# A change to a kernel

A Trainium2 kernel in raw Bass. Each change is traced through the code before it is run; then its result is given, and at the end why.

## The inputs

From the reference program:

~~~python
kernel_name = 'mk_flamingo_gated_d2_seqx_r4_d0e684'
~~~

The reference program's inputs, by name, type and shape:

~~~text
x: float32 [16, 100, 256]
ctx_1024: float32 [16, 361, 256]
g_xattn: float32 [2]
g_ffn: float32 [2]
L0_xattn_in_proj_weight: float32 [768, 256]
L0_xattn_in_proj_bias: float32 [768]
L0_xattn_out_proj_weight: float32 [256, 256]
L0_xattn_out_proj_bias: float32 [256]
L0_xattn_lambda_q1: float32 [8]
L0_xattn_lambda_k1: float32 [8]
L0_xattn_lambda_q2: float32 [8]
L0_xattn_lambda_k2: float32 [8]
L0_ffn_Wq: float32 [16, 16, 256]
L0_ffn_bq: float32 [16, 16]
L0_ffn_Wk: float32 [16, 16, 256]
L0_ffn_bk: float32 [16, 16]
L0_ffn_Wv: float32 [16, 16, 256]
L0_ffn_bv: float32 [16, 16]
L0_ffn_We: float32 [8, 256, 256]
L0_ffn_be: float32 [8, 256]
L0_ffn_Wsw: float32 [8, 256]
L0_ffn_bsw: float32 [8]
L0_ffn_gamma: float32 [256]
L0_ffn_beta: float32 [256]
L1_xattn_W: float32 [256, 512]
L1_xattn_b: float32 [256]
L1_ffn_Wr: float32 [256, 8]
L1_ffn_W1: float32 [8, 256, 384]
L1_ffn_W2: float32 [8, 384, 256]
L1_ffn_W3: float32 [8, 256, 384]
~~~

## The kernel

This version passes the check below. Parts that the changes do not touch are left out, as marked.

~~~python
from contextlib import ExitStack
import math
import concourse.bass as bass
from concourse import mybir
F32 = mybir.dt.float32
BF16 = mybir.dt.bfloat16
ALU = mybir.AluOpType
ACT = mybir.ActivationFunctionType
AX = mybir.AxisListType
B, T, D = 16, 100, 256
S = 361
H, HD = 16, 16
SUB = HD // 2
KC = D // 128
SC = 3
SP_ = SC * 128
SCALING = 1.0 / math.sqrt(SUB)
LAMBDA_INIT = 0.8 - 0.6 * math.exp(-0.3 * 0)
EPS = 1e-5
RING = 3
BRING = 4
K_PARTS = (0, 0, 0, 1, 1, 2)
Q_PARTS = (0, 1, 2, 0, 1, 0)
G = len(K_PARTS)
E = 8
CAP = int(1.2 * B * T / E)
# ... lines 27 to 29 left out
ROWS = 16 * G
def batch(off, i=None, stride=3):
    return (i, off, stride)
def later(n, d):
    return (n[0], n[1] + d, n[2])
def count(n, per, extra):
    return n[1] * per + extra if n[0] is None else n[0] * (n[2] * per) + (n[1] * per + extra)
def slot(n, ring=3):
    return n[1] % ring
# ... lines 39 to 41 left out
def uses_value(n, per, ring=None):
    return (uses(n, ring) + 1) * per
def exists(n, total=16):
    return n[0] is not None or 0 <= n[1] < total
def at(n, width=1):
    if n[0] is None:
        return slice(n[1] * width, n[1] * width + width)
    return bass.ds(n[0] * (n[2] * width) + n[1] * width, width)
def at_batch(tensor, n):
    return tensor[:, n[1], :] if n[0] is None else tensor[:, at(n), :].rearrange("p b d -> p (b d)")
def wait(eng, sem, value):
    if not isinstance(value, int) or value > 0:
        eng.wait_ge(sem, value)
def waits(eng, settled, *pairs):
    if all(isinstance(v, int) for _, v in pairs):
        for sem, value in pairs:
            wait(eng, sem, value)
        return
    values = [(sem, v if isinstance(v, int) else eng.snap(eng.to_reg(v))) for sem, v in pairs]
    eng.wait_ge(*settled)
    for sem, value in values:
        wait(eng, sem, value)
def schedule(eng, body, first, last, rolled=2, stride=3, turns=4):
    for n in range(first, rolled):
        body(batch(n, stride=stride))
    with eng.Fori(0, turns) as i:
        for u in range(stride):
            body(batch(rolled + u, i, stride))
    for n in range(rolled + stride * turns, last + 1):
        body(batch(n, stride=stride))
def cross_attention(nc, x, ctxT, w, X1, pooled, prefetch, prefetched, consts):
    with ExitStack() as ctx:
        sb = lambda name, shape, dt=F32: ctx.enter_context(nc.sbuf_tensor("a_" + name, shape, dt))
        ps = lambda name: ctx.enter_context(nc.psum_tensor("a_" + name, [128, 512], F32))
        sem = lambda name: nc.alloc_semaphore("a_" + name)
# ... lines 77 to 86 stand in the diff
        gate, tgate = sb("gate", [128, 1]), sb("tgate", [128, 1])
        coef = sb("coef", [128, 4, 4])
        xin = ring("xin", [T, D])
        ctxs = ring("ctx", [128, KC, S])
        Kst = ring("Kst", [ROWS + 2, H, SP_], BF16)
        Qst = ring("Qst", [ROWS + 2, H, 2 * T], BF16)
        V = ring("V", [128, SC, H, 32])
        mx = ring("mx", [T, 2 * H])
# ... lines 95 to 98 left out
        qf = sb("qf", [128, KC, 2, T])
# ... lines 100 to 102 left out
        mrow = [sb(f"mrow{a}", [H, 2, T], BF16) for a in range(2)]
        probs = [sb(f"probs{k}", [128, 4 * T]) for k in range(6)]
        O = sb("O", [128, 4, 2 * T])
# ... lines 106 to 115 stand in the diff
        kst_in = [sem(f"kst_in{s}") for s in range(RING)]
        qst_in = [sem(f"qst_in{s}") for s in range(RING)]
        mrow_in = [[sem(f"mrow_in{a}{s}") for s in range(RING)] for a in range(2)]
        ln_steps, rstd_ok, xn_ok = sem("ln_steps"), sem("rstd_ok"), sem("xn_ok")
        csum_ok = sem("csum_ok")
        qsplit, ksplit = sem("qsplit"), sem("ksplit")
        m_filled, m_reduced = sem("m_filled"), sem("m_reduced")
        e_filled, e_done = sem("e_filled"), sem("e_done")
        av_done, o_ok = sem("av_done"), sem("o_ok")
# ... lines 125 to 128 left out
        TURNS = [("f0", -1), ("f1", -1), ("p0", 2), ("p1", 2), ("p2", 2), ("f2", -1), ("p3", 2),
                 ("f3", -1), ("p4", 2), ("mA", 1), ("p5", 2), ("p6", 2), ("mB", 1)]
        NAMES = [u for u, _ in TURNS]
        filled = {u: sem("filled_" + u) for u in NAMES}
        taken = {u: sem("taken_" + u) for u in NAMES}
        bank = {u: pX[k % 2] for k, u in enumerate(NAMES)}
        def free_bank(eng, n, u):
            k = NAMES.index(u)
            before = [(n, *t) for t in TURNS[:k]][::-1] + [(later(n, -1), *t) for t in TURNS][::-1]
            for m, name, d in before:
# ... lines 139 to 159 stand in the diff
                nF, nM, nP, nL = later(n, -1), later(n, 1), later(n, 2), later(n, 3)
                if exists(nL):
                    load(nL)
                if exists(nF):
                    sp.dma_start(xres[slot(nF)][:], x[at(nF)]).then_inc(res_in[slot(nF)], 16)
# ... lines 165 to 171 left out
                if exists(nP):
                    waits(sp, loaded, (ksplit, count(nP, 4, 4)))
                    for g in range(G):
                        sp.dma_start(Kst[slot(nP)][16 * g:16 * g + 16, :, 0:S], kpart[:, K_PARTS[g]]).then_inc(kst_in[slot(nP)], 16)
                if exists(nM):
                    rows(nM, 1)
            def rows(n, a):
# ... lines 179 to 185 stand in the diff
                sp.dma_start(dst, src).then_inc(prefetched, 16)
            schedule(sp, body, 0, B, rolled=1)
            sp.wait_ge(part_ok, 2)
            sp.dma_start(pooled_dram, part[:]).then_inc(part_out, 16)
# ... lines 190 to 206 stand in the diff
                src = full[:].rearrange("p c s t -> p c (s t)") if full is qf else full[:]
                pool.tensor_copy(part[:, 0], src).then_inc(steps, 1)
                pool.wait_ge(steps, count(n, 4, 1))
                pool.tensor_tensor(rem[:], src, part[:, 0], ALU.subtract).then_inc(steps, 1)
                waits(pool, started, (steps, count(n, 4, 2)))
                pool.tensor_copy(part[:, 1], rem[:]).then_inc(steps, 1)
                pool.wait_ge(steps, count(n, 4, 3))
                pool.tensor_tensor(part[:, 2], rem[:], part[:, 1], ALU.subtract).then_inc(steps, 1)
            def body(n):
                nF, nP = later(n, -1), later(n, 2)
                if exists(nP):
# ... lines 218 to 223 stand in the diff
                    split(nP, qf, qrem, qpart, qsplit, taken["p1"], qst_in)
                    split(nP, kf, krem, kpart, ksplit, taken["p3"], kst_in)
            schedule(pool, body, -2, B)
        AT = dict(f0=0, f1=2, p0=3, p1=5, p2=7, f2=8, p3=9, f3=11, p4=12, mA=15, p5=16, p6=18, mB=24)
# ... lines 228 to 234 stand in the diff
                    return
                free_bank(pe, n, u)
# ... lines 237 to 271 left out
                elif u == "f3":
                    pe.wait_ge(taken["f2"], count(stage, 1, 1))
                    for c in range(KC):
                        mm = pe.matmul(X[0:T, 0:D], attnT[:, c, :], Wo[:, c, :], start=(c == 0), stop=(c == KC - 1))
# ... lines 276 to 281 stand in the diff
                for j in range(2):
                    h = 4 * q + 2 * half + j
                    mm = pe.matmul(pE[k % 2][:, 2 * T * j:2 * T * (j + 1)], Kst[slot(n)][:, h, 128 * c:128 * (c + 1)],
                                   Qst[slot(n)][:, h, :], start=True, stop=True)
                mm.then_inc(e_filled, 1)
            def m_tile(n, j):
# ... lines 288 to 305 stand in the diff
            def body(n):
                for k in range(24):
# ... lines 308 to 315 left out
                        if AT[u] == k:
                            use(n, u)
# ... lines 318 to 325 stand in the diff
                mm = pe.matmul(pM[0][0:B, 0:D], csum[:, c, :], W2[:, c, :], start=(c == 0), stop=(c == KC - 1))
# ... lines 327 to 333 stand in the diff
            dve.wait_ge(lam_exp, 1)
            dve.tensor_tensor(lam[:], lame[:, 1:2], lame[:, 0:1], ALU.subtract).then_inc(lam_ok, 1)
            dve.wait_ge(lam_ok, 1)
            dve.tensor_scalar(lam[:], lam[:], -LAMBDA_INIT, 1.0 - LAMBDA_INIT, ALU.add, ALU.mult).then_inc(lam_ok, 1)
            dve.memset(coef[:], 1.0 - LAMBDA_INIT).then_inc(coef_ok, 1)
            dve.wait_ge(lam_ok, 2)
            dve.wait_ge(coef_ok, 1)
            dve.tensor_scalar(coef[:, 1:4:2, :], coef[:, 1:4:2, :], 0.0, lam[:, 0:1], ALU.mult, ALU.add).then_inc(coef_ok, 1)
# ... lines 342 to 348 stand in the diff
                dve.bn_stats(stats[:], xin[s][:]).then_inc(ln_steps, 1)
                waits(dve, loaded, (ln_steps, count(n, 3, 1)))
# ... lines 351 to 357 left out
            def take(n, u):
# ... lines 359 to 363 left out
                if u == "p1":
                    wait(dve, qsplit, count(stage, 4, 0))
                    for s in range(2):
                        r = slice(64 * s, 64 * s + 64)
# ... lines 368 to 379 stand in the diff
                    if exists(m):
                        dve.wait_ge(mrow_in[a][slot(m)], uses_value(m, 32))
                    dve.tensor_scalar(mrow[a][:, 0, :], X[0:16, 0:T], -1.0, None, ALU.mult).then_inc(msplit[a], 1)
                    dve.wait_ge(msplit[a], count(stage, 1, 1))
                    dve.scalar_tensor_tensor(mrow[a][:, 1, :], X[0:16, 0:T], -1.0, mrow[a][:, 0, :], ALU.mult, ALU.subtract).then_inc(taken[u], 1)
# ... lines 385 to 396 left out
                elif u == "f3":
                    dve.wait_ge(resb_ok, count(stage, 1, 1))
                    dve.scalar_tensor_tensor(at_batch(X1, stage), X[0:T, 0:D], tgate[0:T, 0:1], xres[slot(stage)][:], ALU.mult, ALU.add).then_inc(taken[u], 1)
            def body(n):
                nM, nP = later(n, 1), later(n, 2)
# ... lines 402 to 421 stand in the diff
            dve.wait_ge(part_ok, 1)
# ... lines 423 to 428 stand in the diff
            act.wait_ge(weights_in, 16 * 7)
            def take(n, u):
                stage = later(n, dict(TURNS)[u])
# ... lines 432 to 435 left out
                if u == "p0":
                    wait(act, filled["p1"], count(stage, 1, 0))
                    act.activation(xnT[:].rearrange("p c t -> p (c t)"), X[:, 0:KC * T], ACT.Copy).then_inc(taken[u], 1)
                elif u in ("p2", "p3"):
                    m = int(u[1]) - 2
# ... lines 441 to 456 stand in the diff
                        if k >= 8 and k % 6 == 2:
                            sums_out(n, k // 6 - 1)
                        act.wait_ge(e_filled, count(n, 24, k + 1))
                        wait(act, av_done, count(n, 12, (k - 6) // 2 + 1))
# ... lines 461 to 479 stand in the diff
            for name, value in starts.items():
                pool.memset(c[name][:], value).then_inc(made, 1)
            pool.wait_ge(made, len(starts))
# ... lines 483 to 495 left out
            pool.tensor_copy(c["numbers"][:], whole[:]).then_inc(made, 1)
            pool.wait_ge(made, len(starts) + len(selects) + 2)
        @block.scalar
        def _(act):
            act.dma_start(c["tgates"][:], gates.partition_broadcast(128)).then_inc(gates_in, 16)
# ... lines 501 to 514 stand in the diff
    bslot = lambda n: slot(n, BRING)
    with ExitStack() as ctx:
        sb = lambda name, shape, dt=F32: ctx.enter_context(nc.sbuf_tensor("b_" + name, shape, dt))
        ps = lambda name: ctx.enter_context(nc.psum_tensor("b_" + name, [128, 512], F32))
        sem = lambda name: nc.alloc_semaphore("b_" + name)
        ring = lambda name, shape, dt=F32: [sb(f"{name}{s}", shape, dt) for s in range(BRING)]
        ident, identb, neg_half = consts["ident"], consts["identb"], consts["neg_half"]
        far_s, far_t = consts["far_s"], consts["far_t"]
        behind, floor = consts["behind"], consts["floor"]
        Wq, Wk, Wv, Wr, qkb, vb, rb = (W[n_] for n_ in ("wq", "wk", "wv", "wr", "qkb", "vb", "rb"))
        Kst = ring("Kst", [ROWS + 3, H, T], BF16)
        Qst = ring("Qst", [ROWS + 3, H, T], BF16)
        V = ring("V", [T, H, 32])
        mxr = ring("mxr", [T, H])
        mx = ring("mx", [T, H])
# ... lines 530 to 533 left out
        part = sb("part", [128, 3, 2 * KC, T], BF16)
        mrow, mrem = sb("mrow", [H, 3, T], BF16), sb("mrem", [H, T])
        probs = [sb(f"probs{k}", [T, 4 * T]) for k in range(4)]
        O = sb("O", [128, 4, T])
        expm = sb("expm", [T, H])
        later_sum, total = sb("later_sum", [T, H, HD + 1]), sb("total", [T, H, HD + 1])
# ... lines 540 to 546 stand in the diff
        ln_steps, rstd_ok, xn_ok = sem("ln_steps"), sem("rstd_ok"), sem("xn_ok")
        split_steps = sem("split_steps")
        m_filled, m_reduced, m_floored, m_steps = sem("m_filled"), sem("m_reduced"), sem("m_floored"), sem("m_steps")
        e_filled, e_done, av_done, o_ok = sem("e_filled"), sem("e_done"), sem("av_done"), sem("o_ok")
        expm_ok, f_steps, hid_kept = sem("expm_ok"), sem("f_steps"), sem("hid_kept")
        TURNS = [("f1", -1), ("f0", -1), ("p0", 3), ("p1", 3), ("mA", 1), ("f2", -1), ("p2", 3), ("f3", -1)]
        NAMES = [u for u, _ in TURNS]
        filled = {u: sem("filled_" + u) for u in NAMES}
        taken = {u: sem("taken_" + u) for u in NAMES}
        bank = {u: pX[k % 2] for k, u in enumerate(NAMES)}
        def free_bank(eng, n, u):
            k = NAMES.index(u)
            before = [(n, *t) for t in TURNS[:k]][::-1] + [(later(n, -1), *t) for t in TURNS][::-1]
            for m, name, d in before:
                if bank[name] is bank[u] and exists(later(m, d)):
                    wait(eng, taken[name], count(later(m, d), 1, 1))
                    return
        block = ctx.enter_context(nc.Block())
# ... lines 565 to 570 stand in the diff
                    waits(sp, loaded, (m_steps, count(nM, 3, 3)))
                    for r in range(3):
                        sp.dma_start(Qst[bslot(nM)][ROWS + r:ROWS + r + 1, :, :], mrow[:, r, :]).then_inc(mrow_in[bslot(nM)], 16)
                if exists(nP):
                    waits(sp, loaded, (e_filled, count(nP, 4, 4 * (1 - BRING))), (split_steps, count(nP, 4, 4)))
                    for g in range(G):
                        sp.dma_start(Qst[bslot(nP)][16 * g:16 * g + 16, :, :], part[:, Q_PARTS[g], 0:KC]).then_inc(qst_in[bslot(nP)], 16)
                        sp.dma_start(Kst[bslot(nP)][16 * g:16 * g + 16, :, :], part[:, K_PARTS[g], KC:2 * KC]).then_inc(kst_in[bslot(nP)], 16)
# ... lines 579 to 585 stand in the diff
                    pool.wait_ge(consts_ok, k)
                pool.memset(out, value).then_inc(consts_ok, 1)
            started = (consts_ok, len(inits))
            pool.wait_ge(*started)
            def body(n):
                nF, nP = later(n, -1), later(n, 3)
                if exists(nP):
                    pool.wait_ge(ln_steps, count(nP, 3, 3))
                    pool.tensor_tensor(rstd[:], ve[:], neg_half[0:T, :], ALU.pow).then_inc(rstd_ok, 1)
                if exists(nF):
                    waits(pool, started, (f_steps, count(nF, 4, 4)))
                    pool.tensor_copy(at_batch(HID, nF), hid[:]).then_inc(hid_kept, 1)
                if exists(nP):
                    for k in range(2):
                        pool.wait_ge(split_steps, count(nP, 4, 2 * k + 1))
                        out = part[:, 2] if k else rem[:]
                        pool.tensor_tensor(out, rem[:] if k else qk[:], part[:, k], ALU.subtract).then_inc(split_steps, 1)
            schedule(pool, body, -3, B, **run)
# ... lines 604 to 610 stand in the diff
                    return
                free_bank(pe, n, u)
# ... lines 613 to 645 left out
            def m_tile(n, k):
                if k == 0:
                    pe.wait_ge(qst_in[bslot(n)], uses_value(n, 16 * G))
                    pe.wait_ge(kst_in[bslot(n)], uses_value(n, 16 * G))
                wait(pe, m_reduced, count(n, 4, k - 1))
                pe.matmul(pM[k % 2][0:T, 0:4 * T], identb[0:T, 0:T], far_s[:], start=True, stop=True)
                for j in range(4):
                    mm = pe.matmul(pM[k % 2][0:T, T * j:T * (j + 1)], Qst[bslot(n)][0:ROWS, 4 * k + j, :],
# ... lines 654 to 659 stand in the diff
                pe.matmul(pE[k % 2][0:T, 0:4 * T], identb[0:T, 0:T], far_t[:], start=True, stop=True)
                for j in range(4):
# ... lines 662 to 674 left out
            def body(n):
                for step in ("m0 m1 f1 f0 m2 m3 p0 e0 p1 mA e1 f2 a0 p2 e2 a1 f3 e3 a2 a3").split():
                    k = int(step[1]) if step != "mA" else None
                    if step in NAMES:
                        use(n, step)
                    elif step[0] == "m":
                        if exists(later(n, 1)):
                            m_tile(later(n, 1), k)
                    elif exists(n):
                        (e_tile if step[0] == "e" else av)(n, k)
            schedule(pe, body, -3, B, **run)
        @block.vector
# ... lines 687 to 693 stand in the diff
                dve.bn_aggr(mv[:], stats[:]).then_inc(ln_steps, 1)
                dve.wait_ge(ln_steps, count(n, 3, 2))
# ... lines 696 to 744 left out
            def body(n):
                nM, nP = later(n, 1), later(n, 3)
# ... lines 747 to 770 left out
        def _(act):
# ... lines 772 to 793 left out
            def body(n):
                nF, nP = later(n, -1), later(n, 3)
# ... lines 796 to 833 left out
def running_count(dve, link, totals, bufs):
    a, b = bufs
    link(dve.memset(a[:, 0:1, :], 0.0))
    link(dve.tensor_copy(a[:, 1:B, :], totals[:, 0:B - 1, :]))
    for d in (1, 2, 4, 8):
# ... lines 839 to 845 stand in the diff
        ps = lambda name: ctx.enter_context(nc.psum_tensor("r_" + name, [128, 512], F32))
        sem = lambda name: nc.alloc_semaphore("r_" + name)
# ... lines 848 to 866 left out
        block = ctx.enter_context(nc.Block())
        @block.sync
        def _(sp):
            sp.dma_start(We[:], w["we"]).then_inc(we_in, 16)
            sp.dma_start(be[:].rearrange("p e d -> p (e d)"), w["be"].partition_broadcast(128)).then_inc(we_in, 16)
            sp.wait_ge(sent, 16 * B)
            ready = (sent, 16 * B)
            def body(n):
                nL = later(n, 2)
                if exists(nL, BLOCKS):
                    waits(sp, ready, (turned, count(nL, 1, -3)))
                    sp.dma_start(xs[slot(nL, 4)][:], table[at(nL, HALF), :]).then_inc(xs_in[slot(nL, 4)], 16)
                if exists(n, BLOCKS):
                    waits(sp, ready, (ys_ok, count(n, 1, 1)))
                    sp.dma_start(done_table[at(n, HALF), :], ys[slot(n, 2)][:]).then_inc(y_out[slot(n, 2)], 16)
            schedule(sp, body, **run)
            for h in range(2):
                sp.wait_ge(y_out[h], 16 * E)
        @block.scalar
        def _(act):
            act.wait_ge(diff_ok, 1)
            act.activation(expd[:], diff[:], ACT.Exp).then_inc(exp_ok, 1)
            def body(n):
                nL = later(n, 1)
                if exists(nL, BLOCKS):
                    act.wait_ge(turned, count(nL, 1, 1))
                    wait(act, y_ok, count(nL, 1, -1))
                    act.activation(xT[slot(nL, 2)][:].rearrange("p c t -> p (c t)"), pT[slot(nL, 2)][:, 0:KC * HALF], ACT.Copy).then_inc(xT_ok, 1)
            schedule(act, body, **run)
        @block.tensor
        def _(pe):
# ... lines 898 to 921 left out
        def _(dve):
# ... lines 923 to 952 left out
            def body(n):
                if exists(n, BLOCKS):
                    dve.wait_ge(y_ok, count(n, 1, 1))
                    m = later(n, -2)
                    if exists(m, BLOCKS):
                        dve.wait_ge(y_out[slot(m, 2)], uses_value(m, 16, 2))
                    e = uses(n, 2)
                    dve.tensor_tensor(ys[slot(n, 2)][:], pY[slot(n, 2)][0:HALF, 0:D],
                                      be[0:HALF].rearrange("p e f -> p (e f)")[:, bass.ds(e * D, D)], ALU.add).then_inc(ys_ok, 1)
            schedule(dve, body, **run)
# ... lines 963 to 969 stand in the diff
def middle(nc, W, X, EMB, HID, RL, weight_kept, pooled_dram, done_table, from_row, consts):
    with ExitStack() as ctx:
        sb = lambda name, shape, dt=F32: ctx.enter_context(nc.sbuf_tensor("m_" + name, shape, dt))
        ps = lambda name: ctx.enter_context(nc.psum_tensor("m_" + name, [128, 512], F32))
        sem = lambda name: nc.alloc_semaphore("m_" + name)
        pair = lambda make, name, *shape: [make(f"{name}{h}", *shape) for h in range(2)]
        tg, neg_half, ident = consts["tgates"], consts["neg_half"], consts["ident"]
# ... lines 977 to 987 left out
        STEPS = dict(A=4, B=5, D=4)
# ... lines 989 to 992 left out
        block = ctx.enter_context(nc.Block())
# ... lines 994 to 997 left out
        def _(sp):
            sp.dma_start(pooled[:].rearrange("p b d -> p (b d)"), pooled_dram.rearrange("b d -> (b d)").partition_broadcast(T)).then_inc(part_in, 16)
        @block.gpsimd
        def _(pool):
# ... lines 1002 to 1054 left out
            def body(n):
                turn(n, "C")
                turn(n, "R")
                multiply(n, "C")
                multiply(n, "R")
# ... lines 1060 to 1071 left out
            def body(n):
                turned_rows(n, "C")
                turned_rows(n, "R")
                m = at_stage(n, "R")
                if m:
                    waits(act, ready, (xn_ok["R"], count(m, 1, 1)))
                    act.activation(at_batch(EMB, m), xn["R"][slot(m, 2)][:], ACT.Copy).then_inc(kept, 1)
# ... lines 1079 to 1110 left out
                    step(m, "B", 1, lambda: dve.scalar_tensor_tensor(at_batch(X, m), temp[s][:], rstd["A"][s][:, 0:1], at_batch(X, m), ALU.mult, ALU.add))
# ... lines 1112 to 1153 left out
def second_mixture(nc, w, Ws, X, EMB, HID, RL, table, done_table, out, consts):
    U32, I32 = mybir.dt.uint32, mybir.dt.int32
    W13, W2s, ws_in, ws_value = Ws
    with ExitStack() as ctx:
        sb = lambda name, shape, dt=F32: ctx.enter_context(nc.sbuf_tensor("t_" + name, shape, dt))
        ps = lambda name: ctx.enter_context(nc.psum_tensor("t_" + name, [128, 512], F32))
        sem = lambda name: nc.alloc_semaphore("t_" + name)
# ... lines 1161 to 1165 left out
        work, masked, both, rank = (sb(n_, [T, B, E]) for n_ in ("work", "masked", "both", "rank"))
# ... lines 1167 to 1174 left out
        rows = [sb(f"rows{k}", [T, B], U32) for k in range(2)]
# ... lines 1176 to 1183 left out
        sent, summed, out_done = sem("sent"), sem("summed"), sem("out_done")
# ... lines 1185 to 1190 left out
        block = ctx.enter_context(nc.Block())
# ... lines 1192 to 1195 left out
            def body(n):
                nL, nY = later(n, 2), later(n, -1)
                if exists(nL, NB):
                    waits(sp, ready, (turned, count(nL, 1, -3)))
                    sp.dma_start(xs[slot(nL, 4)][:], table[at(nL, 128), :]).then_inc(xs_in[slot(nL, 4)], 16)
                if exists(nY, NB):
                    waits(sp, ready, (ys_ok, count(nY, 1, 1)))
                    sp.dma_start(done_table[at(nY, 128), :], ys[slot(nY, 2)][:]).then_inc(y_out[slot(nY, 2)], 16)
# ... lines 1204 to 1209 left out
        def _(pool):
            pool.wait_ge(rows_ok, 2)
            for b in range(B):
                for k in range(2):
                    pool.indirect_dma_start(table, bass.IndirectOffsetOnAxis(ap=rows[k][:, b:b + 1], axis=0), EMB[:, b, :], None,
                                            bounds_check=NB * 128 - 1, oob_is_err=False).then_inc(sent, 16)
            pool.wait_ge(sent, 16 * 2 * B)
            for h in range(2):
                pool.wait_ge(y_out[h], 16 * NB // 2)
            for b in range(B):
                for k, to in enumerate((HID, EMB)):
                    pool.indirect_dma_start(to[:, b, :], None, done_table, bass.IndirectOffsetOnAxis(ap=rows[k][:, b:b + 1], axis=0)).then_inc(got[b // 4], 16)
# ... lines 1222 to 1289 left out
        def _(dve):
# ... lines 1291 to 1329 left out
            def body(n):
# ... lines 1331 to 1337 left out
                if exists(nY, NB):
                    s, m = slot(nY, 2), later(nY, -2)
                    pairs = [(y_ok, count(nY, 1, 1))]
# ... lines 1341 to 1351 left out
def build(nc, a, out):
    with ExitStack() as ctx:
        sb = lambda name, shape, dt=F32: ctx.enter_context(nc.sbuf_tensor(name, shape, dt))
        dram = lambda name, shape: nc.dram_tensor(name, shape, F32, kind="Internal").ap()
        table0, done0 = dram("table0", [E * CAP, D]), dram("done0", [E * CAP, D])
        table1, done1 = dram("table1", [E1_BLOCKS * 128, D]), dram("done1", [E1_BLOCKS * 128, D])
        pooled_dram = dram("pooled_context", [B, D])
        X, EMB, HID = sb("X", [T, B, D]), sb("EMB", [T, B, D]), sb("HID", [T, B, D])
        RL, weight_kept = sb("RL", [T, B, E]), sb("weight_kept", [T, B])
        from_row = sb("from_row", [T, B], mybir.dt.uint32)
        W = {name: sb(name, shape) for name, shape in dict(
            b_wq=[128, KC, D], b_wk=[128, KC, D], b_wv=[128, KC, D], b_wr=[128, KC, E], b_qkb=[128, 2 * KC], b_vb=[128, D],
# ... lines 1364 to 1371 stand in the diff
            cross_attention(nc, a["x"], a["ctxT"], group("a_"), X, (W["m_w2"], W["m_b1"], pooled_dram), prefetch, prefetched, consts)
        W13, W2s = sb("W13", [128, E, 2, KC, HID2]), sb("W2s", [128, E, HID2 // 128, D])
        ws_in = nc.alloc_semaphore("ws_in")
        with nc.Block() as block:
            @block.sync
            def _(sp):
                sp.dma_start(W13[:], a["w13"]).then_inc(ws_in, 16)
# ... lines 1379 to 1385 stand in the diff
    import numpy as np
    i = {k: np.asarray(v) for k, v in inputs.items()}
# ... lines 1388 to 1390 left out
    def columns(v):
        return np.ascontiguousarray(v.reshape(-1, 128).T)
    win, bin_ = i["L0_xattn_in_proj_weight"], i["L0_xattn_in_proj_bias"]
    flat = lambda k: i["L0_ffn_" + k].reshape(D, D)
    W = i["L1_xattn_W"]
    up = np.stack([i["L1_ffn_W1"], i["L1_ffn_W3"]], axis=1)
    out = {
        "x": i["x"], "ctxT": i["ctx_1024"].reshape(B, S, KC, 128).transpose(0, 3, 2, 1),
# ... lines 1399 to 1406 stand in the diff
        "r_we": i["L0_ffn_We"].reshape(E, D, KC, 128).transpose(3, 0, 2, 1), "r_be": i["L0_ffn_be"].reshape(E * D),
        "m_w1": chunks(W[:, 0:D].T), "m_w2": chunks(W[:, D:].T), "m_wr2": chunks(i["L1_ffn_Wr"]), "m_b1": i["L1_xattn_b"],
# ... lines 1409 to 1423 left out
~~~

## The check

Each version is built for the chip and then run in the instruction-level simulator with its race detector on. The run must end, and the outputs must be finite and agree with the reference within bounds. A version can fail by a data race, a semaphore race, a deadlock, NaN or inf, wrong values, a read of memory that it has not written, or a refusal by the build. The simulator fills memory that was never written with NaN and refuses most reads of bytes that still belong to an earlier tile.

## Change 1, to the kernel above

~~~diff
--- before.py
+++ after.py
@@ -77,10 +77,12 @@
         ring = lambda name, shape, dt=F32: [sb(f"{name}{s}", shape, dt) for s in range(RING)]
         ident, neg_half = consts["ident"], consts["neg_half"]
         W2, b1, pooled_dram = pooled
+        summed = sb("summed", [128, S])
         csum, part = sb("csum", [128, KC, B]), sb("part", [B, D])
         Wq, Wk, Wv, Wo = (sb(n_, [128, KC, D]) for n_ in ("Wq", "Wk", "Wv", "Wo"))
         qb, kb = sb("qb", [128, KC]), sb("kb", [128, KC])
-        vb, ob = sb("vb", [128, D]), sb("ob", [128, D])
+        vb, ob = sb("vb", [128, KC]), sb("ob", [128, D])
+        vbs, both = sb("vbs", [128, KC, T]), sb("both", [128, 1])
         lamv = sb("lamv", [128, 4, SUB])
         lamp = sb("lamp", [128, 2, SUB])
         lamd, lame, lam = sb("lamd", [128, 2]), sb("lame", [128, 2]), sb("lam", [128, 1])
@@ -106,10 +108,13 @@
         rec, rc = sb("rec", [T, 2, 4, 4]), sb("rc", [T, 2, 4, 4])
         numer = sb("numer", [T, 2, 4, 4, HD])
         attn, attnT = sb("attn", [T, D]), sb("attnT", [128, KC, T])
-        pM, pE, pA, pX = ([ps(f"p{c}{s}") for s in range(2)] for c in "MEAX")
+        pM, pE, pX = ([ps(f"p{c}{s}") for s in range(k)] for c, k in (("M", 3), ("E", 2), ("X", 2)))
+        halves = ps("pA")[:].rearrange("p (s t) -> p s t", s=2)
+        pA = [halves[:, s, 0:2 * T] for s in range(2)]
         weights_in, gates_in, consts_ok = sem("weights_in"), sem("gates_in"), sem("consts_ok")
         lam_prod, lam_dot, lam_exp, lam_ok, coef_ok = (sem(n_) for n_ in ("lam_prod", "lam_dot", "lam_exp", "lam_ok", "coef_ok"))
-        tgate_ok, ob_ok = sem("tgate_ok"), sem("ob_ok")
+        tgate_ok, vbs_ok, bias_ps, ob_ok = (sem(n_) for n_ in ("tgate_ok", "vbs_ok", "bias_ps", "ob_ok"))
+        ones_in, v_init = sem("ones_in"), sem("v_init")
         x_in = [sem(f"x_in{s}") for s in range(RING)]
         ctx_in = [sem(f"ctx_in{s}") for s in range(RING)]
         res_in = [sem(f"res_in{s}") for s in range(RING)]
@@ -139,21 +144,25 @@
                 if bank[name] is bank[u] and exists(later(m, d)):
                     wait(eng, taken[name], count(later(m, d), 1, 1))
                     return
+        def m_bank(n, j):
+            return (32 * n[1] + j) % 3
         block = ctx.enter_context(nc.Block())
         @block.sync
         def _(sp):
             loaded = (weights_in, 16 * 7)
-            for dst, name in ((Wq, "wq"), (Wk, "wk"), (Wv, "wv"), (Wo, "wo"), (qb, "qb"), (kb, "kb")):
+            sp.dma_start(xin[0][:], x[0:1]).then_inc(x_in[0], 16)
+            for dst, name in ((Wq, "wq"), (qb, "qb"), (Wk, "wk"), (kb, "kb")):
                 sp.dma_start(dst[:], w[name]).then_inc(weights_in, 16)
-            sp.dma_start(vb[:], w["vb"].partition_broadcast(128)).then_inc(weights_in, 16)
-            sp.dma_start(ob[:], w["ob"].partition_broadcast(128)).then_inc(gates_in, 16)
-            for k in range(4):
-                sp.dma_start(lamv[:, k, :], w["lam"][k].partition_broadcast(128)).then_inc(gates_in, 16)
-            sp.dma_start(gate[:], w["gate"].partition_broadcast(128)).then_inc(gates_in, 16)
+            sp.dma_start(ctxs[0][:], ctxT[0:1]).then_inc(ctx_in[0], 16)
+            for dst, name in ((Wv, "wv"), (Wo, "wo"), (vb, "vb")):
+                sp.dma_start(dst[:], w[name]).then_inc(weights_in, 16)
+            sp.wait_ge(consts["made"], consts["made_value"])
+            for s in range(RING):
+                sp.dma_start(Kst[s][ROWS:ROWS + 2, :, 0:S], consts["onesb"][0:2 * H, :]).then_inc(ones_in, 16)
             def load(n):
                 waits(sp, loaded, (xn_ok, count(n, 1, 1 - RING)))
                 waits(sp, loaded, (filled["p6"], count(n, 1, 1 - RING)))
-                waits(sp, loaded, (csum_ok, count(n, 1, 1 - RING)))
+                waits(sp, loaded, (csum_ok, count(n, 2, 2 * (1 - RING))))
                 sp.dma_start(xin[slot(n)][:], x[at(n)]).then_inc(x_in[slot(n)], 16)
                 sp.dma_start(ctxs[slot(n)][:], ctxT[at(n)]).then_inc(ctx_in[slot(n)], 16)
             def body(n):
@@ -179,7 +188,6 @@
                 waits(sp, loaded, (taken["m" + "AB"[a]], count(n, 1, 1)))
                 for r in range(2):
                     sp.dma_start(Qst[slot(n)][ROWS + r:ROWS + r + 1, 8 * a:8 * a + 8, :], mrow[a][:, r, :]).then_inc(mrow_in[a][slot(n)], 16)
-            load(batch(0))
             for n in (-2, -1):
                 body(batch(n))
             for dst, src in prefetch:
@@ -190,17 +198,10 @@
             sp.wait_ge(part_out, 16)
         @block.gpsimd
         def _(pool):
-            zeros = [Kst[s][:, :, S:SP_] for s in range(RING)] + [V[s][:] for s in range(RING)] + [qf[:]]
-            ones = [Kst[s][ROWS:ROWS + 2, :, 0:S] for s in range(RING)]
-            ones += [V[s][0:r, c, :, HD:HD + 1] for s in range(RING) for c, r in enumerate((128, 128, S - 256))]
-            for k, part in enumerate(zeros + ones):
-                if k:
-                    pool.wait_ge(consts_ok, k)
-                pool.memset(part, 0.0 if k < len(zeros) else 1.0).then_inc(consts_ok, 1)
-            started = (tgate_ok, 1)
+            for s in range(RING):
+                pool.memset(Kst[s][:, :, S:SP_], 0.0).then_inc(consts_ok, 1)
+            started = (consts_ok, RING)
             pool.wait_ge(*started)
-            pool.tensor_scalar(ob[:], ob[:], tgate[:, 0:1], None, ALU.mult).then_inc(ob_ok, 1)
-            pool.wait_ge(ob_ok, 1)
             def split(n, full, rem, part, steps, ready, sent):
                 m = later(n, -1)
                 waits(pool, started, (ready, count(n, 1, 1)), *([(sent[slot(m)], uses_value(m, 16 * G))] if exists(m) else []))
@@ -218,6 +219,8 @@
                     pool.wait_ge(ln_steps, count(nP, 3, 3))
                     pool.tensor_tensor(rstd[:], ve[:], neg_half[0:T, :], ALU.pow).then_inc(rstd_ok, 1)
                 if exists(nF):
+                    if nF[0] is None and nF[1] == 0:
+                        pool.wait_ge(ob_ok, 2)
                     pool.wait_ge(res_in[slot(nF)], uses_value(nF, 16))
                     pool.tensor_tensor(xres[slot(nF)][:], xres[slot(nF)][:], ob[0:T, :], ALU.add).then_inc(resb_ok, 1)
                 if exists(nP):
@@ -228,7 +231,6 @@
         @block.tensor
         def _(pe):
             pe.wait_ge(weights_in, 16 * 7)
-            pe.wait_ge(consts_ok, 19)
             def use(n, u):
                 stage = later(n, dict(TURNS)[u])
                 if not exists(stage):
@@ -276,6 +278,10 @@
                 mm.then_inc(filled[u], 1)
             def e_tile(n, k):
                 q, c, half = k // 6, k % 6 // 2, k % 2
+                if n[0] is None and n[1] == k == 0:
+                    pe.wait_ge(consts_ok, RING)
+                    pe.wait_ge(ones_in, 16 * RING)
+                    pe.wait_ge(ob_ok, 1)
                 if k in (0, 12):
                     pe.wait_ge(mrow_in[k // 12][slot(n)], uses_value(n, 32))
                 wait(pe, e_done, count(n, 24, k - 1))
@@ -288,18 +294,20 @@
                 if j == 0:
                     pe.wait_ge(qst_in[slot(n)], uses_value(n, 16 * G))
                     pe.wait_ge(kst_in[slot(n)], uses_value(n, 16 * G))
-                wait(pe, m_reduced, count(n, 32, j - 1))
-                pe.matmul(pM[j % 2][0:T, 0:S], Qst[slot(n)][0:ROWS, j // 2, T * (j % 2):T * (j % 2 + 1)],
+                wait(pe, m_reduced, count(n, 32, j - 2))
+                pe.matmul(pM[m_bank(n, j)][0:T, 0:S], Qst[slot(n)][0:ROWS, j // 2, T * (j % 2):T * (j % 2 + 1)],
                           Kst[slot(n)][0:ROWS, j // 2, 0:S], start=True, stop=True).then_inc(m_filled, 1)
             def av(n, g):
                 q, c = g // 3, g % 3
                 if g == 0:
                     pe.wait_ge(taken["p6"], count(n, 1, 1))
+                    if n[0] is None and n[1] == 0:
+                        pe.wait_ge(v_init, 6)
                 if c == 0:
                     wait(pe, o_ok, count(n, 4, q - 1))
                 pe.wait_ge(e_done, count(n, 24, 2 * g + 2))
                 for j in range(4):
-                    mm = pe.matmul(pA[q % 2][32 * j:32 * j + 32, 0:2 * T], V[slot(n)][:, c, 4 * q + j, :],
+                    mm = pe.matmul(pA[q % 2][32 * j:32 * j + 32, :], V[slot(n)][:, c, 4 * q + j, :],
                                    probs[(2 * g + j // 2) % 6][:, 2 * T * (j % 2):2 * T * (j % 2 + 1)],
                                    start=(c == 0), stop=(c == SC - 1))
                 mm.then_inc(av_done, 1)
@@ -318,8 +326,13 @@
                 if exists(n):
                     av(n, 11)
                 use(n, "mB")
-            schedule(pe, body, -2, B)
-            pe.wait_ge(csum_ok, B)
+            body(batch(-2))
+            pe.wait_ge(vbs_ok, 1)
+            for c in range(KC):
+                mm = pe.matmul(pE[0][0:T, 0:D], vbs[:, c, :], Wo[:, c, :], start=(c == 0), stop=(c == KC - 1))
+            mm.then_inc(bias_ps, 1)
+            schedule(pe, body, -1, B)
+            pe.wait_ge(csum_ok, 2 * B)
             pe.wait_ge(prefetched, 16 * len(prefetch))
             pe.wait_ge(m_reduced, 32 * B)
             for c in range(KC):
@@ -327,7 +340,14 @@
             mm.then_inc(part_ps, 1)
         @block.vector
         def _(dve):
-            dve.wait_ge(gates_in, 16 * 6)
+            for s in range(RING):
+                dve.memset(V[s][:], 0.0).then_inc(v_init, 1)
+            dve.wait_ge(v_init, RING)
+            for s in range(RING):
+                dve.memset(V[s][:, 0:2, :, HD:HD + 1], 1.0).then_inc(v_init, 1)
+                dve.memset(V[s][0:S - 256, 2, :, HD:HD + 1], 1.0)
+            dve.memset(qf[:], 0.0)
+            dve.wait_ge(gates_in, 16 * 3)
             dve.tensor_tensor(lamp[:], lamv[:, 0:4:2, :], lamv[:, 1:4:2, :], ALU.mult).then_inc(lam_prod, 1)
             dve.wait_ge(lam_prod, 1)
             dve.tensor_reduce(lamd[:], lamp[:], AX.X, ALU.add).then_inc(lam_dot, 1)
@@ -342,7 +362,9 @@
             dve.wait_ge(coef_ok, 2)
             loaded = (weights_in, 16 * 7)
             dve.wait_ge(*loaded)
-            dve.wait_ge(consts_ok, 19)
+            dve.tensor_scalar(both[:], lam[:], 1.0 - LAMBDA_INIT, None, ALU.add).then_inc(coef_ok, 1)
+            dve.wait_ge(coef_ok, 3)
+            dve.tensor_scalar(vbs[:], vb[:].unsqueeze(2).broadcast_to([128, KC, T]), both[:, 0:1], None, ALU.mult).then_inc(vbs_ok, 1)
             def norm(n):
                 s = slot(n)
                 dve.wait_ge(x_in[s], uses_value(n, 16))
@@ -368,12 +390,6 @@
                         ins = dve.tensor_tensor(qf[r, :, s, :], X[r, 0:2 * T].rearrange("p (c t) -> p c t", c=KC),
                                                 qb[r, :].unsqueeze(2).broadcast_to([64, KC, T]), ALU.add)
                     ins.then_inc(taken[u], 1)
-                elif u in ("p4", "p5", "p6"):
-                    k = int(u[1]) - 4
-                    r = min(128, S - 128 * k)
-                    wait(dve, av_done, count(stage, 12, 12 * (1 - RING)))
-                    dve.tensor_tensor(V[slot(stage)][0:r, k, :, 0:HD], X[0:r, 0:D].rearrange("p (h d) -> p h d", h=H),
-                                      vb[0:r, :].rearrange("p (h d) -> p h d", h=H), ALU.add).then_inc(taken[u], 1)
                 elif u in ("mA", "mB"):
                     a = "AB".index(u[1])
                     m = later(stage, -1)
@@ -402,20 +418,23 @@
                 if exists(nP):
                     norm(nP)
                 for k in range(25):
-                    for u in ("f0", "f1", "p1", "f3", "p4", "mA", "p5", "p6", "mB"):
+                    for u in ("f0", "f1", "p1", "f3", "mA", "mB"):
                         if AT[u] == k - 1:
                             take(n, u)
                     if k == 1 and exists(nP):
                         norm_end(nP)
-                    if k == 10 and exists(nP):
-                        dve.wait_ge(ctx_in[slot(nP)], uses_value(nP, 16))
-                        dve.tensor_reduce(csum[:, :, at(nP)], ctxs[slot(nP)][:], AX.X, ALU.add).then_inc(csum_ok, 1)
                     if k < 24 and exists(nM):
                         for j in range(4 * k // 3, 4 * (k + 1) // 3):
                             dve.wait_ge(m_filled, count(nM, 32, j + 1))
-                            dve.tensor_reduce(mx[slot(nM)][:, j:j + 1], pM[j % 2][0:T, 0:S], AX.X, ALU.max).then_inc(m_reduced, 1)
+                            dve.tensor_reduce(mx[slot(nM)][:, j:j + 1], pM[m_bank(nM, j)][0:T, 0:S], AX.X, ALU.max).then_inc(m_reduced, 1)
                 take(n, "mB")
-            schedule(dve, body, -2, B)
+            body(batch(-2))
+            dve.wait_ge(bias_ps, 1)
+            dve.tensor_tensor(ob[0:T], ob[0:T], pE[0][0:T, 0:D], ALU.add).then_inc(ob_ok, 1)
+            dve.wait_ge(ob_ok, 1)
+            dve.wait_ge(tgate_ok, 1)
+            dve.tensor_scalar(ob[0:T], ob[0:T], tgate[0:T, 0:1], None, ALU.mult).then_inc(ob_ok, 1)
+            schedule(dve, body, -1, B)
             dve.wait_ge(part_ps, 1)
             dve.wait_ge(prefetched, 16 * len(prefetch))
             dve.scalar_tensor_tensor(part[:], pM[0][0:B, 0:D], 1.0 / S, b1[0:B, :], ALU.mult, ALU.add).then_inc(part_ok, 1)
@@ -423,6 +442,9 @@
             dve.tensor_scalar(part[:], part[:], consts["tgates"][0:B, 1:2], None, ALU.mult).then_inc(part_ok, 1)
         @block.scalar
         def _(act):
+            act.dma_start(lamv[:].rearrange("p k d -> p (k d)"), w["lam"].partition_broadcast(128)).then_inc(gates_in, 16)
+            act.dma_start(gate[:], w["gate"].partition_broadcast(128)).then_inc(gates_in, 16)
+            act.dma_start(ob[:], w["ob"].partition_broadcast(128)).then_inc(gates_in, 16)
             act.wait_ge(lam_dot, 1)
             act.activation(lame[:], lamd[:], ACT.Exp).then_inc(lam_exp, 1)
             act.activation(tgate[:], gate[:], ACT.Tanh).then_inc(tgate_ok, 1)
@@ -441,16 +463,28 @@
                     wait(act, ksplit, count(stage, 4, 0))
                     ins = act.activation(kf[:, m, :], X[:, 0:S], ACT.Identity, bias=kb[:, m:m + 1])
                     ins.then_inc(taken[u], 1)
+                elif u in ("p4", "p5", "p6"):
+                    k = int(u[1]) - 4
+                    r = min(128, S - 128 * k)
+                    wait(act, av_done, count(stage, 12, 12 * (1 - RING)))
+                    if stage[0] is None and stage[1] < RING:
+                        act.wait_ge(v_init, RING)
+                    act.activation(V[slot(stage)][0:r, k, :, 0:HD], X[0:r, 0:D].rearrange("p (h d) -> p h d", h=H), ACT.Copy).then_inc(taken[u], 1)
                 elif u == "f2":
                     wait(act, filled["f3"], count(stage, 1, 0))
                     act.activation(attnT[:].rearrange("p c t -> p (c t)"), X[:, 0:KC * T], ACT.Copy).then_inc(taken[u], 1)
+            started = (tgate_ok, 1)
+            def sum_context(n):
+                for c in range(KC):
+                    waits(act, started, (ctx_in[slot(n)], uses_value(n, 16)), (csum_ok, count(n, 2, c)))
+                    act.activation(summed[:], ctxs[slot(n)][:, c, :], ACT.Copy, accum_out=csum[:, c, at(n)]).then_inc(csum_ok, 1)
             def sums_out(n, q):
                 act.wait_ge(av_done, count(n, 12, 3 * q + 3))
                 wait(act, filled["f0" if q < 2 else "f1"], count(n, 1, 0))
-                act.activation(O[:, q, :], pA[q % 2][:, 0:2 * T], ACT.Copy).then_inc(o_ok, 1)
+                act.activation(O[:, q, :], pA[q % 2], ACT.Copy).then_inc(o_ok, 1)
             def body(n):
                 for k in range(24):
-                    for u in ("p0", "p2", "p3", "f2"):
+                    for u in ("p0", "p2", "p3", "f2", "p4", "p5", "p6"):
                         if AT[u] == k - 1:
                             take(n, u)
                     if exists(n):
@@ -461,19 +495,30 @@
                         act.activation(probs[k % 6][:], pE[k % 2][:, 0:4 * T], ACT.Exp, scale=SCALING).then_inc(e_done, 1)
                 if exists(n):
                     sums_out(n, 3)
+                if exists(later(n, 2)):
+                    sum_context(later(n, 2))
             schedule(act, body, -2, B)
-def constants(nc, ctx, gates, tables):
+            act.wait_ge(csum_ok, 2 * B)
+def zeroed(tables, zero):
+    pairs = []
+    for table in tables:
+        rows = table.rearrange("(p k) d -> p (k d)", p=128)
+        for a in range(0, rows.shape[1], zero.shape[1]):
+            b = min(a + zero.shape[1], rows.shape[1])
+            pairs.append((rows[:, a:b], zero[:, 0:b - a]))
+    return pairs
+def constants(nc, ctx, gates):
     sb = lambda name, shape, dt=F32: ctx.enter_context(nc.sbuf_tensor("c_" + name, shape, dt))
     made = nc.alloc_semaphore("c_made")
-    c = dict(ident=sb("ident", [128, 128]), identb=sb("identb", [128, 128], BF16), neg_half=sb("neg_half", [128, 1]),
+    c = dict(onesb=sb("onesb", [3 * H, S], BF16), ident=sb("ident", [128, 128]), identb=sb("identb", [128, 128], BF16), neg_half=sb("neg_half", [128, 1]),
              far_s=sb("far_s", [T, 4 * T], BF16), far_t=sb("far_t", [T, 4 * T], BF16), behind=sb("behind", [T, T]),
              before=sb("before", [T, T]), ones=sb("ones", [T, T]), floor=sb("floor", [128, 1]),
              numbers=sb("numbers", [T, E1_BLOCKS]), zero=sb("zero", [128, 1024]), tgates=sb("tgates", [128, 4]))
     whole = sb("whole", [T, E1_BLOCKS], mybir.dt.int32)
+    starts = dict(ident=0.0, identb=0.0, neg_half=-0.5, far_s=0.0, far_t=0.0, behind=1.0, before=1.0, ones=1.0, floor=0.0, zero=0.0, onesb=1.0)
     gates_in, gates_ok = nc.alloc_semaphore("c_gates_in"), nc.alloc_semaphore("c_gates_ok")
-    c["tables_zero"] = nc.alloc_semaphore("c_tables_zero")
+    c["made"], c["made_value"] = made, len(starts)
     FAR = -1.0e30
-    starts = dict(ident=0.0, identb=0.0, neg_half=-0.5, far_s=0.0, far_t=0.0, behind=1.0, before=1.0, ones=1.0, floor=0.0, zero=0.0)
     with nc.Block() as block:
         @block.gpsimd
         def _(pool):
@@ -501,14 +546,6 @@
             act.wait_ge(gates_in, 16)
             act.activation(c["tgates"][:], c["tgates"][:], ACT.Tanh).then_inc(gates_ok, 1)
             act.wait_ge(gates_ok, 1)
-        @block.sync
-        def _(sp):
-            sp.wait_ge(made, len(starts))
-            for table in tables:
-                rows = table.rearrange("(p k) d -> p (k d)", p=128)
-                for a in range(0, rows.shape[1], 1024):
-                    b = min(a + 1024, rows.shape[1])
-                    sp.dma_start(rows[:, a:b], c["zero"][:, 0:b - a]).then_inc(c["tables_zero"], 16)
     return c
 def self_attention(nc, W, X1, EMB, HID, RL, consts):
     run = dict(rolled=2, stride=BRING, turns=2)
@@ -540,7 +577,7 @@
         rec = sb("rec", [T, H])
         hid, hidT = sb("hid", [T, D]), sb("hidT", [128, KC, T])
         pM, pE, pA, pX = ([ps(f"p{c}{s}") for s in range(2)] for c in "MEAX")
-        consts_ok = sem("consts_ok")
+        consts_ok, ones_in = sem("consts_ok"), sem("ones_in")
         qst_in = [sem(f"qst_in{s}") for s in range(BRING)]
         kst_in = [sem(f"kst_in{s}") for s in range(BRING)]
         mrow_in = [sem(f"mrow_in{s}") for s in range(BRING)]
@@ -565,6 +602,8 @@
         @block.sync
         def _(sp):
             loaded = (W["in"], W["in_value"])
+            for s in range(BRING):
+                sp.dma_start(Kst[s][ROWS:ROWS + 3, :, :], consts["onesb"][:, 0:T]).then_inc(ones_in, 16)
             def body(n):
                 nM, nP = later(n, 1), later(n, 3)
                 if exists(nM):
@@ -579,7 +618,7 @@
             schedule(sp, body, -3, B, **run)
         @block.gpsimd
         def _(pool):
-            inits = [(Kst[s][ROWS:ROWS + 3, :, :], 1.0) for s in range(BRING)] + [(V[s][:], 0.0) for s in range(BRING)]
+            inits = [(V[s][:], 0.0) for s in range(BRING)]
             inits += [(V[s][:, :, HD:HD + 1], 1.0) for s in range(BRING)]
             for k, (out, value) in enumerate(inits):
                 if k:
@@ -604,7 +643,7 @@
         @block.tensor
         def _(pe):
             pe.wait_ge(W["in"], W["in_value"])
-            pe.wait_ge(consts_ok, 3 * BRING)
+            pe.wait_ge(consts_ok, 2 * BRING)
             def use(n, u):
                 stage = later(n, dict(TURNS)[u])
                 if not exists(stage):
@@ -654,6 +693,8 @@
                                    Kst[bslot(n)][0:ROWS, 4 * k + j, :], start=False, stop=True, skip_group_check=True)
                 mm.then_inc(m_filled, 1)
             def e_tile(n, k):
+                if n[0] is None and n[1] == k == 0:
+                    pe.wait_ge(ones_in, 16 * BRING)
                 if k == 0:
                     pe.wait_ge(mrow_in[bslot(n)], uses_value(n, 48))
                 wait(pe, e_done, count(n, 4, k - 1))
@@ -687,7 +728,7 @@
         def _(dve):
             loaded = (W["in"], W["in_value"])
             dve.wait_ge(*loaded)
-            dve.wait_ge(consts_ok, 3 * BRING)
+            dve.wait_ge(consts_ok, 2 * BRING)
             def norm(n):
                 dve.bn_stats(stats[:], at_batch(X1, n)).then_inc(ln_steps, 1)
                 waits(dve, loaded, (ln_steps, count(n, 3, 1)))
@@ -839,7 +880,7 @@
         link(dve.tensor_copy(b[:, 0:d, :], a[:, 0:d, :]))
         link(dve.tensor_tensor(b[:, d:B, :], a[:, d:B, :], a[:, 0:B - d, :], ALU.add))
         a, b = b, a
-def first_mixture(nc, w, EMB, HID, RL, table, done_table, weight_kept, from_row, consts):
+def first_mixture(nc, w, EMB, HID, RL, table, done_table, weight_kept, from_row, tables_zero, consts):
     U32 = mybir.dt.uint32
     with ExitStack() as ctx:
         sb = lambda name, shape, dt=F32: ctx.enter_context(nc.sbuf_tensor("r_" + name, shape, dt))
@@ -963,7 +1004,7 @@
         @block.gpsimd
         def _(pool):
             pool.wait_ge(rows_ok, 1)
-            pool.wait_ge(consts["tables_zero"], consts["tables_zero_value"])
+            pool.wait_ge(*tables_zero)
             for b in range(B):
                 pool.indirect_dma_start(table, bass.IndirectOffsetOnAxis(ap=to_row[:, b:b + 1], axis=0), HID[:, b, :], None,
                                         bounds_check=E * CAP - 1, oob_is_err=False).then_inc(sent, 16)
@@ -1364,8 +1405,8 @@
             b_rb=[128, E], m_w1=[128, KC, D], m_w2=[128, KC, D], m_wr2=[128, KC, E], m_b1=[128, D], m_gamma=[128, D], m_beta=[128, D]).items()}
         prefetch = [(t[:], a[name] if len(a[name].shape) > 1 else a[name].partition_broadcast(128)) for name, t in W.items()]
         prefetched = nc.alloc_semaphore("prefetched")
-        consts = constants(nc, ctx, a["gates"], (table0, table1))
-        consts["tables_zero_value"] = 16 * (4 + 8)
+        consts = constants(nc, ctx, a["gates"])
+        prefetch += zeroed((table0, table1), consts["zero"])
         group = lambda prefix, of=a: {k[len(prefix):]: v for k, v in of.items() if k.startswith(prefix)}
         loaded = {"in": prefetched, "in_value": 16 * len(prefetch)}
         with nc.cleanup_on_exit():
@@ -1379,7 +1420,7 @@
                 sp.dma_start(W2s[:], a["w2s"]).then_inc(ws_in, 16)
         with nc.cleanup_on_exit():
             self_attention(nc, dict(group("b_", W), **loaded), X, EMB, HID, RL, consts)
-        first_mixture(nc, group("r_"), EMB, HID, RL, table0, done0, weight_kept, from_row, consts)
+        first_mixture(nc, group("r_"), EMB, HID, RL, table0, done0, weight_kept, from_row, (prefetched, 16 * len(prefetch)), consts)
         middle(nc, dict(group("m_", W), **loaded), X, EMB, HID, RL, weight_kept, pooled_dram, done0, from_row, consts)
         second_mixture(nc, None, (W13, W2s, ws_in, 32), X, EMB, HID, RL, table1, done1, out, consts)
 def arrays_of(inputs):
@@ -1399,8 +1440,8 @@
         "gates": np.concatenate([i["g_xattn"], i["g_ffn"]]),
         "a_wq": chunks(win[0:D][order].T), "a_wk": chunks(win[D:2 * D][order].T), "a_wv": chunks(win[2 * D:].T),
         "a_wo": chunks(i["L0_xattn_out_proj_weight"].T), "a_qb": columns(bin_[0:D][order]), "a_kb": columns(bin_[D:2 * D][order]),
-        "a_vb": bin_[2 * D:], "a_ob": i["L0_xattn_out_proj_bias"], "a_gate": i["g_xattn"][0:1],
-        "a_lam": np.stack([i["L0_xattn_lambda_" + k] for k in ("q1", "k1", "q2", "k2")]),
+        "a_vb": columns(bin_[2 * D:]), "a_ob": i["L0_xattn_out_proj_bias"], "a_gate": i["g_xattn"][0:1],
+        "a_lam": np.stack([i["L0_xattn_lambda_" + k] for k in ("q1", "k1", "q2", "k2")]).reshape(-1),
         "b_wq": chunks(flat("Wq")[order].T), "b_wk": chunks(flat("Wk")[order].T), "b_wv": chunks(flat("Wv").T),
         "b_wr": chunks(i["L0_ffn_Wsw"].T), "b_qkb": columns(np.concatenate([i["L0_ffn_bq"].reshape(D)[order], i["L0_ffn_bk"].reshape(D)[order]])),
         "b_vb": i["L0_ffn_bv"].reshape(D), "b_rb": i["L0_ffn_bsw"],
~~~

### Trace

1. Hunks in order.
- Allocations: `summed`, `vbs`, `both`; `vb` becomes [128, KC]. PSUM: `pM` 3 banks, `pE` 2, `pX` 2, and one `pA` bank cut into `halves`. New semaphores `vbs_ok`, `bias_ps`, `ones_in`, `v_init`.
- `m_bank(n, j)`; sync loads reordered; ones rows of `Kst` by DMA from `onesb`; `load` waits on `csum_ok` with 2 per batch; `load(batch(0))` inlined.
- Pool: only the `Kst` pad memsets remain; `ob` scaling leaves; wait `ob_ok` 2 at batch 0.
- PE: `consts_ok, 19` dropped; first-trip waits in `e_tile` and `av`; `m_tile` waits `j - 2`; bias matmul into `pE[0]`.
- DVE: memsets of `V` and `qf`; `both`, `vbs`; p4 to p6 and `csum` leave; `ob` fold.
- ACT: three DMAs on `gates_in`; p4 to p6 copies; `sum_context`; `sums_out` reads `pA[q % 2]`.
- `zeroed` joins `prefetch`; `onesb`, `made_value`.
- `self_attention`: ones by DMA, `consts_ok` 2 * BRING, `ones_in` wait.
- `first_mixture` waits on `prefetched`; host layouts of `a_vb`, `a_lam`.

2. PSUM space and layout. 3 + 2 + 2 + 1 = 8 banks, which fits. `halves` is [128, 2, 256] of one [128, 512] fp32 tensor, one 2 KiB bank. `pA[0]` is columns 0 to 199 and `pA[1]` is columns 256 to 455. Both cover all 128 partitions, since `av` writes `32 * j:32 * j + 32` for j = 0 to 3.

3. Does the shared bank break accumulation? The Trainium skill, "PSUM — Partial Sum Buffer", states that a first matmul clears the written bits of the whole bank on the quadrants it writes, while the data stays. `av` runs g = 0, 1, 2 for q = 0, then g = 3, 4, 5 for q = 1. Each j has its own quadrant, and c = 0, 1, 2 of one q finish before the next q starts. No group is open when another starts in the same quadrant, so the sums stay right.

4. Are PE's write and ACT's read of that bank kept apart? The printed lines:
- PE, at c == 0: `wait(pe, o_ok, count(n, 4, q - 1))`, then `pe.wait_ge(e_done, count(n, 24, 2 * g + 2))`.
- ACT: `act.wait_ge(av_done, count(n, 12, 3 * q + 3))`, then the Copy of `pA[q % 2]` with `.then_inc(o_ok, 1)`.

Batch 0, q = 1, g = 3: the `o_ok` value is 0, so `wait` emits nothing; `e_done` must reach 8, meaning the exps k = 0 to 7 are done. On ACT, `if k >= 8 and k % 6 == 2: sums_out(n, k // 6 - 1)` places `sums_out(0, 0)` at k = 8, after exp 7 and before exp 8. It needs `av_done` 3, raised by g = 2.

So after exp 7 and g = 2, ACT may read columns 0 to 199 while PE writes columns 256 to 455 of the same bank in all four quadrants. The same page states that a TensorE write and a ScalarE read in one bank and quadrant collide even at disjoint columns. PE's wait covers only the read of q - 2, which suited two separate banks.

5. Could another wait close step 4? `e_tile(n, k)` waits `e_done` at k - 1. A value of 9, which implies exp 8 and so follows the Copy's issue, appears first at `e_tile` k = 10. The PE line that places `av(n, g)` among the `e_tile` calls is left out. The printed tail shows `av(n, 11)` after the k loop. g = 3 itself waits for `e_done` 8, which is exp 7 and comes before the Copy, so the printed lines give no completion edge from the Copy to g = 3. The gap repeats: q = 2 (g = 6, `o_ok` 1, `e_done` 14) meets `sums_out(n, 1)` at k = 14; q = 3 meets k = 20. Next batch, g = 0 waits `o_ok` at 4n - 1, leaving `sums_out(n - 1, 3)` open. Last batch 15, q = 3: it waits for 62 while the read of q = 2 is increment 63. This is an unordered bank conflict.

6. `m_bank`. The running tile index is 32n + j. In the loop n = 3i + off, and 96i mod 3 = 0, so `n[1]` suffices. Batch 0: banks 0, 1, 2, 0; tile 3 waits `m_reduced` 1, the reduce of tile 0. Batch 1, j = 0: index 32, bank 2, waits 30, the reduce of index 29 in bank 2. The final `pM[0]` matmul follows `m_reduced` 512. Bank reuse is covered.

7. `v_init`. Three zero memsets give 3, then per slot one counted ones-memset and one uncounted. PE waits 6 before `av(0, 0)`. The uncounted memset of `V[2]` and `dve.memset(qf[:], 0.0)` have no increment of their own. Later DVE increments (`lam_prod`, `vbs_ok`, `taken`) and DVE's own waits stand between them and their first readers, and `av(0, 0)` writes after PE has waited on `vbs_ok`. Whether a later increment counts as completion of an earlier uncounted memset the Trainium skill does not say; this stays a lesser race suspicion. ACT's copies wait `v_init` 3 and write columns 0 to 15, apart from the ones at column 16.

8. Bias path and deadlock. `gates_in` gets three DMAs and DVE waits 48, the full count; `weights_in` has 4 + 3 = 7. PE runs body -2, then waits `vbs_ok`, which DVE raises before its body. DVE's body -2 needs the load on `x_in[0]`, Pool's `rstd_ok` and PE's body -2; then comes `bias_ps`. The `ob` add raises `ob_ok` 1, which `e_tile` awaits before reusing `pE[0]`; the scale raises 2, which Pool awaits. No cycle forms. The factor `both` = `lam` + (1 - LAMBDA_INIT) is the sum of the two `coef` values, and each softmax row sums to one, so the folded bias matches.

9. `csum`. `sum_context(n)` waits `csum_ok` at 2n + c, ordering the writes to `summed`; batches 0 to 15 give 32 = 2 * B. `load(3)` waits 6 - 4 = 2, the end of batch 0 in slot 0. `csum[:, c, at(n)]` is one column per partition.

10. Ones rows. `onesb[0:32, :]` holds 32 × 361 elements, as does `Kst[s][96:98, :, 0:S]` (2 × 16 × 361). The sync queue waits `made` 11; `onesb` is the eleventh memset. `m_tile` reads rows `0:ROWS` only; `e_tile` waits `ones_in` 48 and `consts_ok` 3. In `self_attention`, 48 × 100 matches 3 × 16 × 100, `ones_in` 64 is awaited, and eight inits give 8. `prefetch` grows before `loaded` is formed, so each `16 * len(prefetch)` is the full count.

11. Weighing. Counts, shapes and banks add up, and no deadlock or wrong value shows. The first fault is the shared `pA` bank: `av(0, 3)` writes it with no printed wait on the Copy of `sums_out(0, 0)`, and this recurs every quarter. The uncounted memsets rank below it and point to the same class. The forecast is a data race in the form of a PSUM bank conflict.

Verdict before the run: it fails with a data race (chance of passing: 14 in 100).

### Result

The version failed with a data race.

~~~text
RaceCondition: Single-core race (core 0)
WRITE(a_Kst0) without proper synchronization with prior op WRITE(a_Kst0) which is Pool instruction #26, but this WRITE is only synchronized with Pool instructions through #25. The current op is SDMA packets on HWDGE queue of SP (qSPDynamicHW) engines 0,1 (#9 on engine 0).
The two writes touch different bytes of one aligned 4-byte SBUF block, which the hardware read-modify-writes as a unit.
Prior Instruction I-478 :  PL Memset out=[dt.bfloat16@a_Kst0_set+361:[[6144, 98], [384, 16], [1, 23]]] mode=Const constant=0  update:S[a_consts_ok]++1
Current Instruction I-117 :  SP DMACopy wait:S[c_made]>=11 out=[dt.bfloat16@a_Kst0_set+589824:[[6144, 2], [384, 16], [1, 361]]] in=[dt.bfloat16@c_onesb_set:[[361, 32], [1, 1], [1, 361]]] queue=qSPDynamicHW mode=Copy oob_is_err=True cce_op=AluOpType.bypass single_packet=False ant_dge_precooked=False  update:S[a_ones_in]+=16
~~~

## Trying a fix

The message sets the Pool memset of `Kst[0][:, :, S:SP_]` (I-478, Pool #26) against the SP copy of `onesb` into `Kst[0][ROWS:ROWS + 2, :, 0:S]` (I-117). With S = 361 in bf16, element 360 lies in bytes 720 and 721 of a 768-byte head row, and element 361 in bytes 722 and 723. They share one aligned 4-byte word, so one write can undo the other. The copy waits only for `c_made` 11, while the memset raises `a_consts_ok`. The new `Kst[s][ROWS:ROWS + 2, :, 0:S]` copy in the sync block set this off; Pool formerly made both writes in turn. The copies must follow all three pad memsets. One wait before the loop covers every slot. The `kpart` copies already follow through `ksplit`, and the copies in `self_attention` fill whole 200-byte rows.

~~~diff
--- before.py
+++ after.py
@@ -158,4 +158,5 @@
                 sp.dma_start(dst[:], w[name]).then_inc(weights_in, 16)
             sp.wait_ge(consts["made"], consts["made_value"])
+            sp.wait_ge(consts_ok, RING)
             for s in range(RING):
                 sp.dma_start(Kst[s][ROWS:ROWS + 2, :, 0:S], consts["onesb"][0:2 * H, :]).then_inc(ones_in, 16)
~~~

Pool raises `consts_ok` exactly `RING` = 3 times, once per pad memset and before any wait of its own in this block, so the new wait ends and orders the shared words. It adds no memory and no cycle. The main risk is a fault hidden so far: `pA` is one bank, and `av(n, 3)` has no printed wait on the Copy in `sums_out(n, 0)`. If the check judges PSUM by bank, that race shows next. Chance of passing: 50 in 100.

The patched version failed with a data race.

~~~text
PsumBankConflict: PSUM bank conflict (core 0): Activation READ(a_pA) and the earlier PE WRITE(a_pA) both use PSUM bank 7, partitions 0-31, and nothing orders them: the earlier instruction is PE instruction #122 and engine Activation is only synchronized with PE instructions through #114. Two engines may not access one 2048-byte PSUM bank within the same 32-partition quadrant at the same time, reads included and whether or not their bytes overlap (here partitions 0-31 on PE and 0-127 on Activation): the bank is one single-ported RAM per partition and the hardware does not arbitrate. On trn2 the NEFF runs to completion and NRT reports TRAINIUM_NC_ERROR_TYPE_PSUM_COLLISION (NRT_EXEC_COMPLETED_WITH_ERR, code 1004), a colliding read can return corrupted data and a colliding Activation or DVE write is mostly dropped; measured for every pairing of a PE write, an Activation read or write and a DVE read or write in one block, clean across quadrants and across banks. Order the two with a semaphore wait, or put them on different banks. (neuron-cc's scheduler fences such pairs, in a pass concour
~~~

### A second try, on top of the first

The `a_Kst0` race no longer shows: the first cause held, and a fault it hid appears. Steps 4 and 5 of the trace found this one. The message, cut at its end, sets the Activation read of `a_pA` against PE write #122 in bank 7, partitions 0-31, while Activation is synchronized only through PE #114. The change put both `pA` halves into one bank but left `wait(pe, o_ok, count(n, 4, q - 1))`, which at q = 1 of batch 0 waits for nothing. `e_done` 8 follows exp 7, while `sums_out(0, 0)` stands before exp 8, so `av(0, 3)` can write beside that Copy. The first write of quarter q must follow all 4n + q earlier Copies. Two full banks would exceed eight, so the wait is the place. The reverse order already holds through `av_done` 3q + 3.

~~~diff
--- before.py
+++ after.py
@@ -306,5 +306,5 @@
                         pe.wait_ge(v_init, 6)
                 if c == 0:
-                    wait(pe, o_ok, count(n, 4, q - 1))
+                    wait(pe, o_ok, count(n, 4, q))
                 pe.wait_ge(e_done, count(n, 24, 2 * g + 2))
                 for j in range(4):
~~~

Copy and writes of `pA` now alternate, also across batches: at q = 0 the wait is 4n, which covers `sums_out(n - 1, 3)`. The new risk is a deadlock. Each awaited Copy needs `av_done` from groups already issued and fills of earlier turns; at k = 8 Activation first takes `p2`, which PE fills at k = 7, likely before `av(n, 3)`, whose call is left out. The other bank counts recount well, though a third fault may remain. Chance of passing: 80 in 100.

The patched version passed the check.

The run passes with both waits. The pass, in the simulator and not on a chip, confirms their order and that no deadlock arises, including at the placement of `av` on left-out lines, which the last forecast guessed. Both patches cure their faults. The last gives up the overlap of one quarter's matmuls with the previous quarter's Copy, so `halves` no longer buys any; the one-bank `pA` and the third `pM` bank stay. The first wait was tested alone and left the bank conflict; the second was not tested without the first. The first try says that the copies "must follow all three pad memsets". That is stricter than the rule: each copy has to be ordered only with the pad memset of its own slot, and one wait for all three is the simple form.

## Why change 1 failed

Two rules decide the case. Before the change both writes were Pool's, and the Pool chain `pool.wait_ge(consts_ok, k)` ordered them.

The second is the one step 3 did not need and step 4 quoted: two engines may not access one PSUM bank in the same quadrant at once, even at disjoint columns. Before the change each `pA` was a bank of its own, so a wait on the Copy of quarter q - 2 was enough.

On a chip the two differ. The first message says that the hardware read-modify-writes the block, while the Trainium skill, "SBUF — State Buffer", reports DMAs writing exactly the intended bf16 bytes; whether the two concurrent writes do harm there is unsettled (not run). The bank collision is measured on trn2, by the second message.

The trace in hindsight. The trace named a real fault, but not the first one. Step 11's "The first fault is the shared `pA` bank" is false: the first run stopped at the two writes to `Kst[0]`. Step 10 checked sizes, `made` 11 and the readers' waits, and did not compare the DMA with the pad memset.

Steps 4 and 5 hold on the deciding point. Their counts (62 against 63) recount, and the second run reported the bank conflict once the first fault was cured. Step 5 rested partly on left-out PE lines. Its claim that the next batch leaves `sums_out(n - 1, 3)` open overlooks that g = 0 also waits `e_done` at 24n + 2, raised by exps that ACT issues after that Copy. For the same reason step 11's "this recurs every quarter" is too wide: the gap lies before quarters 1, 2 and 3 of each batch.

Step 7's uncounted memsets stay in the patched version, which settles that doubt for the simulator only.

To carry over. When one of two chained engine writes to neighbouring parts of an SBUF tensor moves to a DMA, compute the byte address at which their ranges meet. If it is not a multiple of 4, as at an odd element of a 4-byte-aligned bf16 row, both touch one 4-byte word, so check that a wait still orders them. When two PSUM buffers are merged into one bank, recount each wait that relied on their being separate.
